# A change to a kernel

A Trainium2 kernel in raw Bass. Each change is traced through the code before it is run; then its result is given, and at the end why.

## The inputs

The reference program's inputs, by name, type and shape:

~~~text
L0_attn_x: float32 [4, 1024, 256]
L0_attn_w_attn: float32 [768, 256]
L0_attn_w_proj: float32 [256, 256]
L0_ffn_gate_w: float32 [8, 256]
L0_ffn_gate_b: float32 [8]
L0_ffn_expert_bias: float32 [8]
L0_ffn_w1: float32 [8, 256, 1024]
L0_ffn_b1: float32 [8, 1024]
L0_ffn_w2: float32 [8, 1024, 256]
L0_ffn_b2: float32 [8, 256]
~~~

## The kernel

This version passes the check below. Parts that the changes do not touch are left out, as marked.

~~~python
from contextlib import ExitStack
import concourse.bass as bass
from concourse import mybir
F32 = mybir.dt.float32
F16 = mybir.dt.float16
BF16 = mybir.dt.bfloat16
I32 = mybir.dt.int32
ALU = mybir.AluOpType
ACT = mybir.ActivationFunctionType
X_AX = mybir.AxisListType.X
B, T, D = 4, 1024, 256
NT = B * T
NC = NT // 128
CPB = T // 128
H = 16
E = 8
F = 1024
NS = NT // 128 + E - 1
XSH = 10
R = 8
LAG = 12
NR = 8
# ... lines 23 to 30 stand in the diff
class Count:
    def __init__(self, sem):
        self.sem, self.n = sem, 0
    def up(self):
        self.n += 1
# ... lines 36 to 45 stand in the diff
        def sb(name, shape, dt):
# ... lines 47 to 53 stand in the diff
        XR = [sb(f"XR{i}", [128, 512], F32) for i in range(R)]
        xT = [sb(f"xT{i}", [128, 512], F16) for i in range(2)]
        WA = sb("WA", [128, 2, 2, 776], F16)
        AR = sb("AR", [128, 8960], F32)
        L = sb("L", [128, NC, E], F32)
# ... lines 59 to 61 left out
        rsn = sb("rsn", [128, 2, 2, 2], F32)
        nv = sb("nv", [128, 4], F32)
        nr = sb("nr", [128, 2], F32)
        DN = sb("DN", [128, 16], F32)
        tri16 = sb("tri16", [128, 128], BF16)
        one16 = sb("one16", [128, 128], BF16)
# ... lines 68 to 85 left out
        def ar(a, n, dt=F32):
            v = AR[:, a:a + n]
            return v if dt == F32 else v.bitcast(dt)
        def cc(a, n, p=128):
# ... lines 90 to 105 stand in the diff
        SQ = ar(1552, 1552).rearrange("p (k n) -> p k n", k=2)
        ONF = ar(3200, 128)
# ... lines 108 to 121 stand in the diff
        TT = RT[:, 72:144]
        TTC = TT.rearrange("p (e c) -> p e c", e=E)
# ... lines 124 to 133 left out
        PLX = C16[:, D_P:D_P + 1024].rearrange("p (n c) -> p n c", c=8)
        SLX = C16[:, D_SL:D_SL + 32 * NS].rearrange("p (s c) -> p s c", c=32)
# ... lines 136 to 142 stand in the diff
        IDZ, IDP = (WAF[:, o:o + 2 * NS].bitcast(F32) for o in (1970, 2050))
        PKF = WAF[:, 2130:2130 + 2 * NP].bitcast(F32)
        AO = [t[:, :].bitcast(F16).rearrange("p (n c) -> p n c", c=8) for t in XR[0:4]]
        wt = cc(C_WT, 8)
        NG = 6
        XG = [ar(o, 512) for o in (0, 512, 1024, 1536, 7168, 7680)]
        B2 = ar(2048, 2048)
        OUT = [ar(4096 + i * 256, 256) for i in range(3)]
# ... lines 151 to 170 left out
        def weights(n):
            ex, i, q = n // 8, n % 8 // 4, n % 4
            src = staged(n, 1)
# ... lines 174 to 179 left out
        def eights(p, first):
            g = (p - first) // 8
            return g if (p - first) % 8 == 0 and 0 <= g < NC // 8 else None
        def new_quarters(p):
            if p < NC:
                return range(max(2 * (p - 5), 0), max(2 * (p - 4), 0))
            return range(min(2 * (NC - 5) + 3 * (p - NC), NW), min(2 * (NC - 5) + 3 * (p - NC) + 3, NW))
# ... lines 187 to 198 left out
        d_gat = [sem(f"d_gat{i}") for i in range(NG)]
        d_sca = [sem(f"d_sca{i}") for i in range(3)]
        p_ones, p_id, p_one16, p_tri, p_v32 = (sem(n) for n in ("p_ones", "p_id", "p_one16", "p_tri", "p_v32"))
        t_bmx, v_bmd, t_bma, v_eb1 = (sem(n) for n in ("t_bmx", "v_bmd", "t_bma", "v_eb1"))
        v_sq, t_sq, v_sv, a_wa, v_wa, v_bm = (sem(n) for n in ("v_sq", "t_sq", "v_sv", "a_wa", "v_wa", "v_bm"))
# ... lines 204 to 210 stand in the diff
            sem(n) for n in ("v_o16", "v_ox", "t_rk", "v_own", "v_es", "v_eq", "v_ao", "t_ids", "v_ids", "p_xg0",
                             "d_c16"))
        v_rb, t_tx, a_tx, v_out, t_g2 = (sem(f"f_{n}") for n in ("rb", "ptx", "tx", "out", "g2"))
        t_g1, v_h, a_hh, v_hl, t_hd = (sem(f"f_{n}") for n in ("g1", "h", "hh", "hl", "hd"))
        dv, po = Count(sem("dv")), Count(sem("po"))
        def sync(e):
# ... lines 217 to 230 left out
            e.dma_start(CT[:, :], cst).then_inc(d_cst, 16)
# ... lines 232 to 240 left out
            e.dma_start(WPF, wp).then_inc(d_wp, 16)
# ... lines 242 to 245 left out
            for p in range(NC + 5):
                c = p - 5
                if on(c):
                    e.wait_ge(S["res"], c + 1)
# ... lines 250 to 265 left out
        def tensor(e):
# ... lines 267 to 272 left out
            def xt(c):
                e.wait_ge(S["xl"], c + 1)
                if c == 0:
                    e.wait_ge(p_id, 1)
                if c >= 1:
                    e.wait_ge(S["phi"], c)
                for i in range(4):
                    a = e.transpose(PX[:, i * 128:(i + 1) * 128], X16[c % R][:, i * 128:(i + 1) * 128], id16[:, :])
                a.then_inc(S["xt"], 1)
            def x_part(c, l, k):
                return xT[c % 2][:, l * 256 + k * 128:l * 256 + (k + 1) * 128]
            def qk(c):
                e.wait_ge(S["xTc"], c + 1)
                if c == 0:
                    e.wait_ge(v_wa, 1)
                if c >= 1:
                    e.wait_ge(S["kt"], c)
                for j in range(4):
                    n = 0
                    for k in range(2):
                        for xl_, wl in ((0, 0), (1, 0), (0, 1)):
                            n += 1
                            a = e.matmul(PS[0][:, j * 128:(j + 1) * 128], WA[:, wl, k, j * 128:(j + 1) * 128],
                                         x_part(c, xl_, k), start=(n == 1), stop=(n == 6))
                a.then_inc(S["qk"], 1)
            def vg(c):
# ... lines 299 to 308 stand in the diff
                        n += 1
                        a = e.matmul(PS[1][:, 0:264], x_part(c, xl_, k), WA[:, wl, k, 512:776],
                                     start=(n == 1), stop=(n == 6))
                a.then_inc(S["vg"], 1)
# ... lines 313 to 407 stand in the diff
            def mx(p):
                if p % 4 or not 1 <= p // 4 <= E:
# ... lines 410 to 417 stand in the diff
                    return
                ex = p // 4 - 1
                e.wait_ge(v_mm, ex + 1)
# ... lines 421 to 434 stand in the diff
                if p == NC + 2:
                    place(3)
# ... lines 437 to 457 stand in the diff
            e.wait_ge(v_eq, 1)
            for c in range(NC):
                if c % 8 == 0:
                    e.wait_ge(v_ao, c // 8 + 1)
                a = e.matmul(PS[1][:, 0:NS], AO[c // 8][:, :, c % 8], EQS[:, :, c], start=(c == 0), stop=(c == NC - 1))
# ... lines 463 to 521 left out
        def vector(e):
            e.wait_ge(d_wall, 16)
            e.tensor_tensor(SQ, WF, WF, ALU.mult).then_inc(v_sq, 1)
            def sums(c):
                e.wait_ge(d_x[c % R], 16 * (c // R + 1))
                if c >= 1:
                    e.wait_ge(S["na"], c)
                e.bn_stats(st6[:, :], XR[c % R][:, 256:512]).then_inc(S["sums"], 1)
            def na(c):
                e.wait_ge(S["sums"], c + 1)
                if c >= 4:
                    e.wait_ge(S["nn"], c // 2 - 1)
                e.bn_aggr(mv[:, c % 4, :], st6[:, :]).then_inc(S["na"], 1)
            def nb(c):
                e.wait_ge(S["nn"], c // 2 + 1)
                if c >= 1:
                    e.wait_ge(S["xl"], c)
                e.tensor_scalar(XN, XR[c % R][:, 256:512], mv[:, c % 4, 0:1],
                                rsn[:, c // 2 % 2, 0, c % 2:c % 2 + 1],
                                ALU.subtract, ALU.mult).then_inc(S["nb"], 1)
# ... lines 542 to 547 left out
            e.tensor_reduce(nv[:, 1:2], PS[4][:, 0:264], X_AX, ALU.max).then_inc(dv.up(), 1)
# ... lines 549 to 555 left out
            e.tensor_scalar(ni[:, 0:1], ni[:, 0:1], 1.0, None, ALU.add).then_inc(dv.up(), 1)
# ... lines 557 to 560 left out
            e.tensor_scalar(SI[:, 1:2], ni[:, 0:1], 39.0, None, ALU.add).then_inc(dv.up(), 1)
# ... lines 562 to 565 left out
            e.scalar_tensor_tensor(WA[:, 1, :, :], WF, sv(0), WA[:, 0, :, :], ALU.mult, ALU.subtract).then_inc(v_wa, 1)
            e.wait_ge(d_small, 48)
            e.tensor_reduce(BM[:, :], B1[:, :, :], X_AX, ALU.max, apply_absolute_value=True).then_inc(v_bm, 1)
            def largest_b1():
# ... lines 570 to 572 left out
                e.tensor_scalar(BMD[:, 0:8], cc(C_ID, 8, 8), BMD[:, 8:9], None, ALU.mult).then_inc(v_bmd, 1)
            def exponent_b1():
                e.wait_ge(t_bma, 1)
                e.tensor_scalar(EB[:, :], PBA, 2.0 ** -47, 2.0 ** 113, ALU.max, ALU.min).then_inc(v_eb1, 1)
                e.wait_ge(v_eb1, 1)
# ... lines 578 to 580 left out
                e.tensor_scalar(EB[:, :].bitcast(I32), EB[:, :].bitcast(I32), float(1 << 23), None,
                                ALU.add).then_inc(dv.up(), 1)
# ... lines 583 to 619 stand in the diff
                ex = n // 8
                e.wait_ge(d_wm[n % 4], 16 * (n // 4 + 1))
                e.tensor_reduce(MX8[:, n % 8 // 4, n % 4:n % 4 + 1], staged(n, 0), X_AX, ALU.max,
                                apply_absolute_value=True).then_inc(v_wmx, 1)
                if n % 8 == 7:
                    e.wait_ge(v_wmx, n + 1)
                    e.tensor_reduce(MX[:, ex, :], MX8[:, :, :], X_AX, ALU.max).then_inc(v_mx, 1)
            def largest(p):
# ... lines 628 to 631 left out
                e.tensor_reduce(m, PMX, X_AX, ALU.max).then_inc(dv.up(), 1)
                e.wait_ge(dv.sem, dv.n)
                e.tensor_scalar(MMD[:, p // 4 - 1, :], cc(C_ID, 2, 2), m, None, ALU.mult).then_inc(v_mm, 1)
            def scale(p):
                if p % 4 or not 1 <= p // 4 <= E:
                    return
                ex = p // 4 - 1
                m = PMA
                e.wait_ge(t_mxa, ex + 1)
                e.tensor_scalar(m, PMA, 2.0 ** -47, 2.0 ** 113, ALU.max, ALU.min).then_inc(v_sc, 1)
                e.wait_ge(v_sc, 3 * ex + 1)
                e.tensor_scalar(m.bitcast(I32), m.bitcast(I32), EXP, None, ALU.bitwise_and).then_inc(v_sc, 1)
                e.wait_ge(v_sc, 3 * ex + 2)
                e.tensor_scalar(SC[:, ex, :], m.bitcast(I32), -1.0, 268.0 * 2 ** 23,
                                ALU.mult, ALU.add).then_inc(v_sc, 1)
            def scales_ffn():
                m, u = EM[:, :, :].bitcast(I32), float(1 << 23)
                e.wait_ge(v_sc, 3 * E)
                e.tensor_scalar(m, SC[:, :, :], -1.0, 268 * u, ALU.mult, ALU.add).then_inc(dv.up(), 1)
                e.wait_ge(dv.sem, dv.n)
                e.scalar_tensor_tensor(EH[:, :], m[:, :, 0], 9 * u, EB[:, :].bitcast(I32),
                                       ALU.add, ALU.max).then_inc(dv.up(), 1)
# ... lines 654 to 656 left out
                e.scalar_tensor_tensor(TAs[:, :, 1], m[:, :, 1], -155 * u, EH[:, :], ALU.add,
                                       ALU.add).then_inc(dv.up(), 1)
                e.wait_ge(dv.sem, dv.n)
                e.tensor_scalar(TAs[:, :, :], TAs[:, :, :], u, 254 * u, ALU.max, ALU.min)
                e.tensor_tensor(B1S[:, :].rearrange("p (x f) -> p x f", x=E), B1[:, :, :],
                                SB[:, :].bitcast(F32).rearrange("p (x o) -> p x o", o=1).broadcast_to((128, E, 8)),
                                ALU.mult).then_inc(v_ffn, 1)
            def pick_a(g):
# ... lines 665 to 669 left out
                e.wait_ge(S["lg"], 8 * g + 8)
                e.tensor_tensor(R1, L[:, 8 * g:8 * g + 8, :], bm(GBS, 8), ALU.add).then_inc(dv.up(), 1)
# ... lines 672 to 697 left out
            def bases():
# ... lines 699 to 703 left out
                e.tensor_tensor_scan(CSF, cc(C_ONE, 8), NSF, 0.0, ALU.mult, ALU.add).then_inc(dv.up(), 1)
# ... lines 705 to 707 left out
            def own(g):
                e.wait_ge(t_rk, g + 1)
                e.tensor_tensor(R2, PRK[:, :, 0:8].rearrange("p e c -> p c e"), OA[:, 8 * g:8 * g + 8, :],
                                ALU.mult).then_inc(v_own, 1)
            def own_sum(g):
                e.wait_ge(v_own, g + 1)
                e.tensor_reduce(RO[:, 8 * g:8 * g + 8], R2, X_AX, ALU.add).then_inc(dv.up(), 1)
            def own_slot(g):
                ro, ks, ob = (t[:, 8 * g:8 * g + 8] for t in (RO, KS, OB))
                e.wait_ge(dv.sem, dv.n)
                e.tensor_scalar(ob, ro, -63.5, 1.0 / 128, ALU.add, ALU.mult).then_inc(dv.up(), 1)
                e.wait_ge(dv.sem, dv.n)
                e.tensor_scalar(ks, ob, RND, RND, ALU.add, ALU.subtract).then_inc(dv.up(), 1)
                e.wait_ge(dv.sem, dv.n)
                e.scalar_tensor_tensor(PL[:, 8 * g:8 * g + 8], ks, -128.0, ro, ALU.mult, ALU.add).then_inc(dv.up(), 1)
# ... lines 723 to 739 left out
            def places(g):
                e.wait_ge(d_scr[g], 16 * (NC // R))
# ... lines 742 to 744 left out
            def first_slots():
                e.wait_ge(v_wmx, NW)
                e.tensor_tensor(RB8, OA, bm(BAS, NC), ALU.mult).then_inc(dv.up(), 1)
                e.wait_ge(dv.sem, dv.n)
                e.tensor_reduce(OB, RB8, X_AX, ALU.add).then_inc(dv.up(), 1)
                e.wait_ge(dv.sem, dv.n)
                e.tensor_tensor(KT, KS, OB, ALU.add).then_inc(dv.up(), 1)
            def to_slots():
                e.wait_ge(dv.sem, dv.n)
# ... lines 754 to 782 stand in the diff
                    pick_b()
# ... lines 784 to 795 stand in the diff
                    places(1)
                if p == NC + 2:
                    own(3)
# ... lines 799 to 807 stand in the diff
            e.wait_ge(dv.sem, dv.n)
            e.tensor_reduce(ESF, GE, X_AX, ALU.add).then_inc(dv.up(), 1)
            e.wait_ge(t_ids, 1)
            pid = PS[1][:, 0:NS]
            e.tensor_scalar(IDZ, pid, 0.0, 2048.0, ALU.is_equal, ALU.mult).then_inc(dv.up(), 1)
# ... lines 813 to 815 left out
            e.scalar_tensor_tensor(ids[:, :], pid, 2048.0, IDP, ALU.add, ALU.subtract).then_inc(v_ids, 1)
            e.tensor_tensor(ESP, ESF, cc(C_PK, 5 * NP), ALU.mult).then_inc(dv.up(), 1)
            e.wait_ge(dv.sem, dv.n)
            e.tensor_reduce(PKF, ESP.rearrange("p (j i) -> p j i", i=5), X_AX, ALU.add).then_inc(dv.up(), 1)
# ... lines 820 to 827 left out
            def bias(s, q):
# ... lines 829 to 835 left out
                e.scalar_tensor_tensor(H32[h % 2].rearrange("p (f n) -> p f n", f=4),
                                       PS[h % 4][:, :].rearrange("p (f n) -> p f n", f=4),
                                       TAs[:, :, 0][:, bass.ds(at[s], 1)].bitcast(F32), b,
                                       ALU.mult, ALU.add).then_inc(v_h, 1)
# ... lines 840 to 847 left out
            def rest(s):
# ... lines 849 to 853 left out
                e.tensor_tensor(RB[s % 3], XG[s % NG][:, 256:512], B2[:, bass.ds(at[s] * 256, 256)],
                                ALU.add).then_inc(v_rb, 1)
            def add_up(s):
# ... lines 857 to 861 left out
                e.scalar_tensor_tensor(OUT[s % 3], PS[4 + s % 2][:, 0:256], ta, RB[s % 3],
                                       ALU.mult, ALU.add).then_inc(dv.up(), 1)
                e.wait_ge(dv.sem, dv.n)
                e.scalar_tensor_tensor(OUT[s % 3], PS[4 + s % 2][:, 256:512], ta, OUT[s % 3],
                                       ALU.mult, ALU.add).then_inc(v_out, 1)
# ... lines 867 to 879 left out
        def scalar(e):
            e.wait_ge(v_sv, 1)
            e.activation(WA[:, 0, :, :], WF, ACT.Copy, scale=sv(0)).then_inc(a_wa, 1)
            def xh(c):
                e.wait_ge(S["nb"], c + 1)
                e.activation(X16[c % R][:, 0:256], XN, ACT.Copy).then_inc(S["xh"], 1)
            def xTc(c):
                e.wait_ge(S["xt"], c + 1)
                if c >= 2:
                    e.wait_ge(S["vg"], c - 1)
                e.activation(xT[c % 2][:, :], PX, ACT.Copy).then_inc(S["xTc"], 1)
            def relu(c):
# ... lines 892 to 908 stand in the diff
                if c == 0:
                    e.wait_ge(p_v32, 1)
                if c >= 2:
                    e.wait_ge(S["pv"], c - 1)
                e.activation(V32[c % 2][:, :, 0:16], PS[1][:, 0:256].rearrange("p (h e) -> p h e", h=16), ACT.Copy,
                             scale=sv(1)).then_inc(S["vh"], 1)
            def lg(c):
                e.activation(L[:, c, :], PS[1][:, 256:264], ACT.Copy, scale=sv(1)).then_inc(S["lg"], 1)
            def y1(c):
# ... lines 918 to 929 stand in the diff
                src, hi_, _ = weights(n)
                e.wait_ge(a_wsc, n + 1)
                e.activation(hi_, src, ACT.Copy).then_inc(a_whi, 1)
            def w_scale(n):
                if not 0 <= n < NW:
                    return
                src = staged(n, 1)
                e.wait_ge(v_sc, 3 * (n // 8 + 1))
# ... lines 938 to 968 stand in the diff
                    e.wait_ge(t_g1, 2 * (s - 2) + 2)
                e.activation(XT16[s % 2], PT, ACT.Copy).then_inc(a_tx, 1)
            def high(h):
# ... lines 972 to 977 left out
                e.activation(HH[h % 4], H32[h % 2], ACT.Relu).then_inc(a_hh, 1)
# ... lines 979 to 984 left out
        def gpsimd(e):
# ... lines 986 to 992 stand in the diff
                    e.wait_ge(S["nb"], c - 3)
                e.tensor_scalar(r_[:, 1], mv[:, c % 4 - 1:c % 4 + 1, 1], 1e-5, None, ALU.add).then_inc(po.up(), 1)
# ... lines 995 to 1014 stand in the diff
                e.tensor_tensor(x16[:, 256:512], XN, x16[:, 0:256], ALU.subtract).then_inc(S["xl"], 1)
            def km(c):
# ... lines 1017 to 1041 stand in the diff
                    e.tensor_copy(tri16[:, :], TRI).then_inc(p_tri, 1)
                if on(p - 2):
                    km(p - 2)
# ... lines 1045 to 1050 stand in the diff
                    w_lo(n)
            e.wait_ge(S["pv"], NC)
# ... lines 1053 to 1055 left out
            for c in range(NC - R, NC):
# ... lines 1057 to 1089 left out
def kernel(**inputs):
# ... lines 1091 to 1099 left out
    gb = np.ascontiguousarray(np.broadcast_to(np.asarray(inputs[p + "gate_b"])[None], (128, E)))
    eb = np.ascontiguousarray(np.broadcast_to(np.asarray(inputs[p + "expert_bias"])[None], (128, E)))
    w1 = np.ascontiguousarray(np.asarray(inputs[p + "w1"]).reshape(E, 2, 128, F).transpose(0, 2, 1, 3)
                              .reshape(E, 128, 2048))
    w2 = np.ascontiguousarray(np.asarray(inputs[p + "w2"]).reshape(E, 8, 128, D).transpose(0, 2, 1, 3)
                              .reshape(E, 128, 2048))
    b1 = np.ascontiguousarray(np.asarray(inputs[p + "b1"]).reshape(E, 8, 128).transpose(2, 0, 1))
    b2 = np.ascontiguousarray(np.broadcast_to(np.asarray(inputs[p + "b2"]).reshape(1, E * D), (128, E * D)))
# ... lines 1108 to 1116 stand in the diff
    cst[:, C_PK:C_PK + 5 * NP] = (8 ** (np.arange(5 * NP) % 5))[None]
    cst2 = np.ascontiguousarray(np.broadcast_to((np.arange(72) % 9 != 0).astype(np.float32)[None], (128, D_N)))
    cst3 = np.zeros((128, D_N16), np.float16)
    cst3[:, D_P:D_P + 1024] = (np.arange(1024) // 8)[None]
    cst3[:, D_SL:D_SL + 32 * NS] = (np.arange(32 * NS) // 32)[None]
# ... lines 1122 to 1128 stand in the diff
                    ("w2", w2), ("b2", b2), ("cst", cst), ("cst2", cst2), ("cst3", cst3), ("tri", tri)):
        arrays[f"in_{name}"] = a
# ... lines 1131 to 1135 left out
~~~

## The check

Each version is built for the chip and then run in the instruction-level simulator with its race detector on. The run must end, and the outputs must be finite and agree with the reference within bounds. A version can fail by a data race, a semaphore race, a deadlock, NaN or inf, wrong values, a read of memory that it has not written, or a refusal by the build. The simulator fills memory that was never written with NaN and refuses most reads of bytes that still belong to an earlier tile. The race detector takes semaphore waits and drains, with what follows from them, as order. Queue order serves between TensorE's matmuls and transposes, except in the row-tile case below; on another engine it does not order a compute instruction's write after an earlier compute instruction's read, whatever the distance. It also counts as data races, when nothing orders them, two engines on one PSUM bank and 32-partition quadrant, reads included; two matmuls from different row tiles of one tiling mode into one bank and quadrant; and two Pool instructions in which different Q7 cores both read or both write the same 16 partitions, the cores being counted from each operand's start partition. A wait on an engine's compute instruction covers its earlier compute instructions. Most reads of SBUF or PSUM bytes last written under another tensor's name are refused, padding included.

## Change 1, to the kernel above

~~~diff
--- before.py
+++ after.py
@@ -23,8 +23,8 @@
 NP = (NS + 4) // 5
 NW = 8 * E
 EXP = 255 << 23
-C_ID, C_MASK, C_ME, C_MH, C_ONE, C_WT, C_SL, C_PK, C_T, C_N = (
-    0, 128, 256, 258, 266, 274, 282, 282 + 5 * NP, 282 + 10 * NP, 283 + 10 * NP)
+C_ID, C_MASK, C_ME, C_ONE, C_WT, C_SL, C_PK, C_N = (
+    0, 128, 192, 194, 202, 210, 210 + 5 * NP, 210 + 10 * NP)
 D_N = 72
 D_P, D_SL, D_ID, D_N16 = (0, 1024, 1024 + 32 * NS, 1056 + 32 * NS)
 RND = float(3 << 22)
@@ -36,10 +36,6 @@
         return self.sem
 def on(c):
     return 0 <= c < NC
-def n_inter(c):
-    return c - c // CPB
-def n_state(c):
-    return c + 1 - (c + 1) // CPB
 def program(nc, x, wall, wp, gb, eb, w1, b1, w2, b2, cst, cst2, cst3, tri, out):
     ctx = ExitStack()
     with ctx:
@@ -47,7 +43,9 @@
             return ctx.enter_context(nc.sbuf_tensor(name, shape, dt))
         def sem(name):
             return ctx.enter_context(nc.semaphore(name))
-        PS = [ctx.enter_context(nc.psum_tensor(f"ps{i}", [128, 512], F32)) for i in range(8)]
+        PSS = [ctx.enter_context(nc.psum_tensor(f"ps{i}", [128, 512], F32)) for i in range(2)]
+        PD = [ctx.enter_context(nc.psum_tensor(f"pd{i}", [128, 1024], F32)) for i in range(3)]
+        PS = [t[:, :] for t in PSS] + [t[:, i * 512:(i + 1) * 512] for t in PD for i in range(2)]
         W = sb("W", [128, E * 8192], F16)
         ST = sb("ST", [128, 4096], F32)
         CT = sb("CT", [128, C_N], F32)
@@ -90,16 +88,18 @@
             return CT[0:p, a:a + n]
         def sv(i):
             return SV[:, i:i + 1].bitcast(F32)
-        QK = [ar(512 * i, 512) for i in range(2)]
+        Q = [ar(256 * i, 256) for i in range(3)]
+        K = [ar(o, 256) for o in (768, 1632)]
         QM = [ar(2048 + 512 * i, 512).rearrange("p (g o n) -> p g o n", g=2, o=2) for i in range(2)]
-        S32 = [ar(3072 + 512 * i, 512) for i in range(4)]
+        S32 = [[ar(3072 + 1024 * i + 512 * j, 512) for j in range(2)] for i in range(2)]
         KT32 = [ar(5120 + 256 * i, 256) for i in range(2)]
         YT1 = ar(5632, 512)
         Y32 = ar(6144, 256)
         YT2 = ar(6400, 256)
         XN = ar(6656, 256)
         V32 = [ar(6912 + 512 * i, 512).rearrange("p (h e) -> p h e", h=16) for i in range(2)]
-        T32 = ar(7936, 512).rearrange("p (g h e) -> p g h e", g=2, h=8)
+        TA, TB = ([ar(7936 + 256 * i + 128 * j, 128).rearrange("p (g o e) -> p g o e", g=2, o=2) for j in range(2)]
+                  for i in range(2))
         WPF = ar(8448, 512).rearrange("p (k n) -> p k n", k=2)
         X16 = [t[:, 0:256].bitcast(F16) for t in XR]
         WF = ar(0, 1552).rearrange("p (k n) -> p k n", k=2)
@@ -108,14 +108,21 @@
         ON2 = ar(1888, 128)[0:2, :]
         TRI = ar(3328, 128)
         ID32 = cc(C_ID, 128)
-        PSC = [PS[i] for i in (2, 3, 4, 7)]
-        PMX = PS[1][0:2, 264:392]
-        PMA = PS[1][:, 392:394]
+        PSC = [PS[2 + r][:, 0:256] for r in range(4)]
+        PST = [PS[4 + s][:, 256:324].rearrange("p (g o e) -> p g o e", g=2, o=2) for s in range(2)]
+        PY = [PS[6 + i][:, 0:256] for i in range(2)]
+        PYT = [PS[6 + g][:, 256:512] for g in range(2)]
+        PYD, PPR = PS[7][:, 256:512], PS[6][:, 256:512]
+        PMX = PS[2][0:2, 256:384]
+        PMA = PS[2][:, 384:386]
         PBX = PS[7][0:8, 0:128]
         PBA = PS[7][:, 128:136]
         PX = PS[0][:, 256:512].bitcast(F16)
-        msk = cc(C_MASK, 128).rearrange("p (o n) -> p o n", o=1).broadcast_to((128, 4, 128))
-        mh = cc(C_MH, 8).rearrange("p (o h z) -> p o h z", o=1, z=1).broadcast_to((128, 2, 8, 17))
+        msk = cc(C_MASK, 64).rearrange("p (a b n) -> p a b n", a=1, b=1).broadcast_to((128, 2, 4, 64))
+        par = cc(C_ME, 2).rearrange("p (g o n) -> p g o n", g=1, n=1).broadcast_to((128, 2, 2, 128))
+        def qk_of(c):
+            q, k = c % 3 * 256, (768, 1632)[c % 2]
+            return AR[:, q:q + 2 * (k - q)].rearrange("p (t n) -> p t n", t=2)[:, :, 0:256]
         VA = ST[:, 0:2048]
         RT = ar(1024, 1024)
         RST = RT[:, 0:D_N]
@@ -136,7 +143,7 @@
         IDX = C16[:, D_ID:D_ID + 32]
         EQS = VA[:, 1152:1776].bitcast(F16).rearrange("p (s c) -> p s c", c=32)
         RB8 = VA[:, 1776:1904].bitcast(BF16).rearrange("p (c e) -> p c e", e=E)
-        PRK = PS[1][:, 400:472].rearrange("p (e c) -> p e c", e=E)
+        PRK = PS[3][:, 256:328].rearrange("p (e c) -> p e c", e=E)
         WAF = WA[:, :, :, :].rearrange("p l k n -> p (l k n)")
         GE = WAF[:, 1248:1248 + 14 * 5 * NP].bitcast(F32).rearrange("p (s e) -> p s e", e=7)
         ESF, ESP = (WAF[:, o:o + 10 * NP].bitcast(F32) for o in (1810, 1890))
@@ -204,7 +211,7 @@
         names = ("sums", "na", "nn", "nb", "xh", "xl", "xt", "xTc", "qk", "relu", "exp", "phi", "km", "sc", "pv", "ktr", "kt",
                  "vg", "vh", "lg", "in", "st", "t32", "y1", "yt1", "y", "yt2", "y2", "pr", "res")
         S = {n: sem(f"s_{n}") for n in names}
-        s_ = [sem(f"s_s{i}") for i in range(4)]
+        s_ = [sem(f"s_s{i}") for i in range(2)]
         v_wmx, a_wsc, a_whi, p_wlo = (sem(n) for n in ("v_wmx", "a_wsc", "a_whi", "p_wlo"))
         v_mx, t_mx, v_mm, t_mxa, v_sc, v_ffn = (sem(n) for n in ("v_mx", "t_mx", "v_mm", "t_mxa", "v_sc", "v_ffn"))
         v_o16, v_ox, t_rk, v_own, v_es, v_eq, v_ao, t_ids, v_ids, p_xg0, d_c16 = (
@@ -299,10 +306,6 @@
                 if c >= 1:
                     e.wait_ge(S["lg"], c)
                     e.wait_ge(S["vh"], c)
-                if (c + 1) // 4 >= 1:
-                    e.wait_ge(v_sc, 3 * ((c + 1) // 4))
-                if eights(c + 1, 13) in (0, 1, 2):
-                    e.wait_ge(v_own, eights(c + 1, 13) + 1)
                 n = 0
                 for k in range(2):
                     for xl_, wl in ((0, 0), (0, 1), (1, 0)):
@@ -313,95 +316,97 @@
             def ktr(c):
                 e.wait_ge(S["phi"], c + 1)
                 for g in range(2):
-                    a = e.transpose(PS[0][:, g * 128:(g + 1) * 128], QK[c % 2][:, 256 + g * 128:384 + g * 128], ID32)
+                    a = e.transpose(PS[0][:, g * 128:(g + 1) * 128], K[c % 2][:, g * 128:(g + 1) * 128], ID32)
                 a.then_inc(S["ktr"], 1)
             def scores(c):
                 e.wait_ge(S["km"], c + 1)
                 if c == 0:
                     e.wait_ge(v_sv, 1)
+                else:
+                    e.wait_ge(s_[0], c)
+                    e.wait_ge(s_[1], c)
+                    e.wait_ge(S["t32"], c)
+                if (c + 2) // 4 >= 1:
+                    e.wait_ge(v_sc, 3 * min((c + 2) // 4, E))
+                n = sum(1 for g in range(NC // 8 - 1) if 8 * g + 13 < c + 3)
+                if n > 0:
+                    e.wait_ge(v_own, n)
+                for g in range(2):
+                    for s in range(2):
+                        t = slice(64 * s, 64 * s + 64)
+                        for r in range(4):
+                            rows = slice(32 * r, 32 * r + 32)
+                            a = e.matmul(PSC[r][t, g * 128:(g + 1) * 128],
+                                         K[c % 2][rows, g * 128 + 64 * s:g * 128 + 64 * s + 64],
+                                         QM[c % 2][rows, g, :, t], start=True, stop=True)
+                a.then_inc(S["sc"], 1)
+            def inter(c):
+                e.wait_ge(S["t32"], c + 1)
+                if c == 0:
                     e.wait_ge(v_eb1, 1)
                 else:
-                    for r in range(4):
-                        e.wait_ge(s_[r], c)
-                if c >= 2:
-                    e.wait_ge(S["res"], c - 1)
+                    e.wait_ge(S["res"], c)
+                first = True
+                for s in range(c % CPB == 0, 2):
+                    state = (TB[(c - 1) % 2], TA[c % 2])[s]
+                    for g in range(2):
+                        o = g * 128 + 64 * s
+                        for r in range(4):
+                            rows = slice(32 * r, 32 * r + 32)
+                            a = e.matmul(PY[r // 2][64 * (r % 2):64 * (r % 2) + 64, o:o + 64], state[rows, g],
+                                         Q[c % 3][rows, o:o + 64], start=first, stop=True, skip_group_check=True)
+                        first = False
+                a.then_inc(S["in"], 1)
+            def pv(c, part):
+                if part == 0:
+                    e.wait_ge(S["vh"], c + 1)
+                    e.wait_ge(s_[0], c + 1)
+                    e.wait_ge(s_[1], c + 1)
                 for g in range(2):
-                    for r in range(4):
-                        rows = slice(32 * r, 32 * r + 32)
-                        a = e.matmul(PSC[r][:, g * 256:(g + 1) * 256], QK[c % 2][rows, 256 + g * 128:384 + g * 128],
-                                     QM[c % 2][rows, g], start=True, stop=True)
-                a.then_inc(S["sc"], 1)
-            def inter(c):
-                if c % CPB == 0:
-                    return
-                e.wait_ge(S["t32"], n_state(c - 1))
-                e.wait_ge(S["y1"], c)
-                for g in range(2):
-                    for i in range(2):
-                        j = 2 * g + i
-                        a = e.matmul(PS[5][:, j * 128:(j + 1) * 128], T32[:, g, 4 * i:4 * i + 4, :],
-                                     QK[c % 2][:, g * 128:(g + 1) * 128], start=(j == 0), stop=True,
-                                     skip_group_check=True)
-                a.then_inc(S["in"], 1)
-            def pv(c):
-                e.wait_ge(S["vh"], c + 1)
-                if c >= 1:
-                    e.wait_ge(S["y1"], c)
-                for i in range(2):
-                    e.wait_ge(s_[2 * i], c + 1)
-                    e.wait_ge(s_[2 * i + 1], c + 1)
-                    for g in range(2):
-                        for t in range(2):
-                            for o in range(2):
-                                j, b = 2 * g + i, 2 * t + o
-                                a = e.matmul(PS[5][32 * b:32 * b + 32, j * 128:(j + 1) * 128],
-                                             V32[c % 2][:, 8 * g + 4 * i + b, :],
-                                             S32[2 * i + t][:, (2 * g + o) * 128:(2 * g + o + 1) * 128],
-                                             start=(c % CPB == 0 and j == 0), stop=True, skip_group_check=True)
-                a.then_inc(S["pv"], 1)
+                    for s in range(2):
+                        t, i = slice(64 * s, 64 * s + 64), (s + part) % 2
+                        o = g * 128 + 64 * s
+                        for b in range(4):
+                            q = (b // 2 * 4 + g * 2 + b % 2) * 64
+                            a = e.matmul(PY[i][32 * b:32 * b + 32, o:o + 64], V32[c % 2][t, 8 * g + 4 * i + b, :],
+                                         S32[c % 2][i][t, q:q + 64], start=False, stop=True, skip_group_check=True)
+                if part == 1:
+                    a.then_inc(S["pv"], 1)
             def st(c):
-                if c % CPB == CPB - 1:
-                    return
                 e.wait_ge(S["kt"], c + 1)
                 e.wait_ge(S["vh"], c + 1)
-                if n_state(c) > 1:
-                    e.wait_ge(S["t32"], n_state(c) - 1)
+                e.wait_ge(s_[1], c + 1)
                 for g in range(2):
-                    a = e.matmul(PS[6][:, g * 136:(g + 1) * 136], KT32[c % 2][:, g * 128:(g + 1) * 128],
-                                 V32[c % 2][:, 8 * g:8 * g + 8, 0:17], start=(c % CPB == 0 and g == 0),
-                                 stop=True, skip_group_check=True)
+                    for s in range(2 - (c % CPB == CPB - 1)):
+                        t = slice(64 * s, 64 * s + 64)
+                        for r in range(4):
+                            rows = slice(32 * r, 32 * r + 32)
+                            a = e.matmul(PST[s][rows, g], KT32[c % 2][t, g * 128 + 32 * r:g * 128 + 32 * r + 32],
+                                         V32[c % 2][t, 8 * g + 2 * r:8 * g + 2 * r + 2, 0:17], start=True, stop=True)
                 a.then_inc(S["st"], 1)
             def yt1(c):
                 e.wait_ge(S["y1"], c + 1)
-                if c == 0:
-                    e.wait_ge(v_eb1, 1)
-                e.wait_ge(s_[0], min(c + 2, NC))
-                if c >= 1:
-                    e.wait_ge(S["res"], c)
                 for j in range(4):
-                    a = e.transpose(PS[2][:, j * 128:(j + 1) * 128], YT1[:, j * 128:(j + 1) * 128], ID32)
+                    a = e.transpose(PYT[j % 2][:, j // 2 * 128:(j // 2 + 1) * 128], YT1[:, j * 128:(j + 1) * 128], ID32)
                 a.then_inc(S["yt1"], 1)
             def yt2(c):
                 e.wait_ge(S["y"], c + 1)
                 for k in range(2):
-                    a = e.transpose(PS[2][:, k * 128:(k + 1) * 128], Y32[:, k * 128:(k + 1) * 128], ID32)
+                    a = e.transpose(PYD[:, k * 128:(k + 1) * 128], Y32[:, k * 128:(k + 1) * 128], ID32)
                 a.then_inc(S["yt2"], 1)
             def pr(c):
                 e.wait_ge(S["y2"], c + 1)
                 if c == 0:
                     e.wait_ge(d_wp, 16)
                 for k in range(2):
-                    a = e.matmul(PS[2][:, 256:512], YT2[:, k * 128:(k + 1) * 128], WPF[:, k, :],
-                                 start=(k == 0), stop=(k == 1))
+                    a = e.matmul(PPR, YT2[:, k * 128:(k + 1) * 128], WPF[:, k, :], start=(k == 0), stop=(k == 1))
                 a.then_inc(S["pr"], 1)
             def place(g):
                 e.wait_ge(v_ox, g + 1)
                 if g == 0:
                     e.wait_ge(p_tri, 1)
                     e.wait_ge(p_one16, 1)
-                n = min(8 * g + 12, NC)
-                e.wait_ge(S["vh"], n)
-                e.wait_ge(S["lg"], n)
+                e.wait_ge(s_[0], min(8 * g + 11, NC))
                 e.matmul(PRK, one16[:, :], OXC, start=True, stop=False)
                 e.matmul(PRK[:, :, 0:8], tri16[:, :], OA[:, 8 * g:8 * g + 8, :].rearrange("p c e -> p e c"),
                          start=False, stop=True).then_inc(t_rk, 1)
@@ -410,8 +415,8 @@
                     return
                 ex = p // 4 - 1
                 e.wait_ge(v_mx, ex + 1)
-                e.wait_ge(S["vh"], min(p - 1, NC))
-                e.wait_ge(S["lg"], min(p - 1, NC))
+                if p >= 3:
+                    e.wait_ge(s_[0], min(p - 2, NC))
                 e.transpose(PMX, MX[:, ex, :], ID32).then_inc(t_mx, 1)
             def mxa(p):
                 if p % 4 or not 1 <= p // 4 <= E:
@@ -421,14 +426,22 @@
                 if ex == 0:
                     e.wait_ge(p_one16, 1)
                 e.matmul(PMA, ON2, MMD[:, ex, :], start=True, stop=True).then_inc(t_mxa, 1)
-            for p in range(NC + 5):
+            for p in range(NC + 4):
                 if on(p - 3):
                     scores(p - 3)
+                if on(p - 4):
+                    inter(p - 4)
+                    pv(p - 4, 0)
+                if on(p - 3):
                     st(p - 3)
+                if on(p - 4):
+                    pv(p - 4, 1)
                 if on(p - 2):
                     ktr(p - 2)
                 if on(p - 1):
                     xt(p - 1)
+                if on(p - 4):
+                    yt1(p - 4)
                 mx(p)
                 if eights(p, 13) in (0, 1, 2):
                     place(eights(p, 13))
@@ -437,21 +450,15 @@
                 if p == 2:
                     e.wait_ge(v_bmd, 1)
                     e.matmul(PBA, ONF[0:8, :], BMD[:, 0:8], start=True, stop=True).then_inc(t_bma, 1)
-                if on(p - 4):
-                    yt1(p - 4)
-                if on(p - 3):
-                    inter(p - 3)
-                mxa(p)
                 if on(p - 1):
                     qk(p - 1)
                 if on(p - 4):
                     yt2(p - 4)
+                mxa(p)
                 if on(p - 1):
                     vg(p - 1)
                 if on(p - 4):
                     pr(p - 4)
-                if on(p - 3):
-                    pv(p - 3)
                 if p == 1:
                     e.wait_ge(v_bm, 1)
                     e.transpose(PBX, BM[:, :], ID32).then_inc(t_bmx, 1)
@@ -583,37 +590,49 @@
                 e.wait_ge(dv.sem, dv.n)
             def phi(c):
                 e.wait_ge(S["exp"], c + 1)
-                e.scalar_tensor_tensor(QK[c % 2], PS[0][:, :], 1.0, QK[c % 2], ALU.min, ALU.add).then_inc(S["phi"], 1)
-            def s_mask(c, r):
+                e.scalar_tensor_tensor(qk_of(c), PS[0].rearrange("p (t n) -> p t n", t=2), 1.0, qk_of(c),
+                                       ALU.min, ALU.add).then_inc(S["phi"], 1)
+            def s_mask(c, i):
                 e.wait_ge(S["sc"], c + 1)
+                if c >= 2:
+                    e.wait_ge(S["pv"], c - 1)
+                src = PD[i][:, :].rearrange("p (r n) -> p r n", r=2)[:, :, 0:256]
+                e.tensor_tensor(S32[c % 2][i].rearrange("p (r b n) -> p r b n", r=2, b=4),
+                                src.rearrange("p r (b n) -> p r b n", b=4), msk, ALU.mult).then_inc(s_[i], 1)
+            def t32(c):
+                e.wait_ge(S["st"], c + 1)
                 if c >= 1:
-                    e.wait_ge(S["pv"], c)
-                e.tensor_tensor(S32[r].rearrange("p (b n) -> p b n", b=4),
-                                PSC[r][:, :].rearrange("p (b n) -> p b n", b=4), msk, ALU.mult).then_inc(s_[r], 1)
-            def t32(c):
-                if c % CPB == CPB - 1:
-                    return
-                e.wait_ge(S["st"], n_state(c))
-                if n_inter(c) > 0:
-                    e.wait_ge(S["in"], n_inter(c))
-                e.tensor_tensor(T32[:, :, :, 0:17], PS[6][:, 0:272].rearrange("p (g h e) -> p g h e", g=2, h=8),
-                                mh, ALU.mult).then_inc(S["t32"], 1)
+                    e.wait_ge(S["in"], c)
+                    e.wait_ge(S["t32"], c)
+                for o in range(2):
+                    if c % CPB == 0:
+                        a = e.tensor_scalar(TA[c % 2][:, :, o, 0:17], PST[0][:, :, o], cc(C_ME + o, 1), None, ALU.mult)
+                    else:
+                        a = e.scalar_tensor_tensor(TA[c % 2][:, :, o, 0:17], PST[0][:, :, o], cc(C_ME + o, 1),
+                                                   TB[(c - 1) % 2][:, :, o, 0:17], ALU.mult, ALU.add)
+                if c % CPB < CPB - 1:
+                    a.then_inc(dv.up(), 1)
+                    e.wait_ge(dv.sem, dv.n)
+                    for o in range(2):
+                        a = e.scalar_tensor_tensor(TB[c % 2][:, :, o, 0:17], PST[1][:, :, o], cc(C_ME + o, 1),
+                                                   TA[c % 2][:, :, o, 0:17], ALU.mult, ALU.add)
+                a.then_inc(S["t32"], 1)
             def y(c):
-                o = PS[2][:, :].rearrange("p (h e) -> p h e", h=16)
-                d = DN[:, :].rearrange("p (h o) -> p h o", o=1)
+                o = PD[2][:, :].rearrange("p (g n) -> p g n", g=2)[:, :, 256:512].rearrange("p g (h e) -> p g h e", h=8)
+                d = DN[:, :].rearrange("p (g h o) -> p g h o", g=2, o=1)
                 e.wait_ge(S["yt1"], c + 1)
-                e.tensor_scalar(d, o[:, :, 16:17], 1e-6, None, ALU.add).then_inc(dv.up(), 1)
+                e.tensor_scalar(d, o[:, :, :, 16:17], 1e-6, None, ALU.add).then_inc(dv.up(), 1)
                 e.wait_ge(dv.sem, dv.n)
                 e.reciprocal(DN[:, :], DN[:, :]).then_inc(dv.up(), 1)
                 e.wait_ge(dv.sem, dv.n)
                 if c >= 1:
                     e.wait_ge(S["yt2"], c)
-                e.tensor_tensor(Y32.rearrange("p (h e) -> p h e", h=16), o[:, :, 0:16],
-                                d.broadcast_to((128, 16, 16)), ALU.mult).then_inc(S["y"], 1)
+                e.tensor_tensor(Y32.rearrange("p (g h e) -> p g h e", g=2, h=8), o[:, :, :, 0:16],
+                                d.broadcast_to((128, 2, 8, 16)), ALU.mult).then_inc(S["y"], 1)
             def res(c):
                 xb = XR[c % R]
                 e.wait_ge(S["pr"], c + 1)
-                e.tensor_tensor(xb[:, 256:512], PS[2][:, 256:512], xb[:, 256:512], ALU.add).then_inc(S["res"], 1)
+                e.tensor_tensor(xb[:, 256:512], PPR, xb[:, 256:512], ALU.add).then_inc(S["res"], 1)
             def w_max(n):
                 if n >= NW:
                     return
@@ -754,29 +773,29 @@
                 e.tensor_tensor(EQS, SLX, bm(KT, NS), ALU.is_equal).then_inc(dv.up(), 1)
                 e.wait_ge(dv.sem, dv.n)
                 e.tensor_tensor(EQS, EQS, bm(IDX, NS), ALU.mult).then_inc(v_eq, 1)
-            for p in range(NC + 3):
+            for p in range(NC + 4):
                 if on(p - 2):
                     phi(p - 2)
                 if p == 2:
                     largest_b1()
                 if on(p - 3):
+                    s_mask(p - 3, 1)
                     s_mask(p - 3, 0)
-                    s_mask(p - 3, 1)
+                    t32(p - 3)
+                if on(p + 2):
+                    sums(p + 2)
+                    na(p + 2)
+                if on(p - 4):
+                    y(p - 4)
                 largest(p)
                 if eights(p, 13) in (0, 1, 2):
                     own(eights(p, 13))
-                if on(p - 4):
-                    y(p - 4)
-                scale(p)
-                if on(p - 3):
-                    s_mask(p - 3, 2)
-                    s_mask(p - 3, 3)
-                    t32(p - 3)
                 if on(p) and p > 0:
                     nb(p)
                 w_max(2 * p)
                 if p == 2:
                     exponent_b1()
+                scale(p)
                 route(p)
                 if p == NC + 1:
                     pick_a(3)
@@ -784,12 +803,11 @@
                     pick_c(3)
                 if p == NC + 2:
                     bases()
+                if p == NC + 3:
+                    to_slots()
+                w_max(2 * p + 1)
                 if on(p - 4):
                     res(p - 4)
-                if on(p + 2):
-                    sums(p + 2)
-                    na(p + 2)
-                w_max(2 * p + 1)
                 if p == NC + 1:
                     ahead(3)
                     places(0)
@@ -799,9 +817,6 @@
                     own_sum(3)
                     own_slot(3)
                     first_slots()
-            y(NC - 1)
-            to_slots()
-            res(NC - 1)
             places(2)
             places(3)
             e.tensor_tensor(GE, bc(cc(C_SL, 5 * NP), 7), bm(CSF[:, 0:7], 5 * NP), ALU.is_ge).then_inc(dv.up(), 1)
@@ -892,17 +907,17 @@
                 e.wait_ge(S["qk"], c + 1)
                 if c >= 2:
                     e.wait_ge(S["sc"], c - 1)
-                if n_inter(c - 2) > 0:
-                    e.wait_ge(S["in"], n_inter(c - 2))
-                e.activation(QK[c % 2], PS[0][:, :], ACT.Relu, scale=sv(1)).then_inc(S["relu"], 1)
+                if c >= 3:
+                    e.wait_ge(S["in"], c - 2)
+                e.activation(qk_of(c), PS[0].rearrange("p (t n) -> p t n", t=2), ACT.Relu, scale=sv(1)).then_inc(S["relu"], 1)
             def exp(c):
                 e.wait_ge(S["relu"], c + 1)
                 e.activation(PS[0][:, :], PS[0][:, :], ACT.Exp, scale=sv(1)).then_inc(S["exp"], 1)
             def kt(c):
                 e.wait_ge(S["ktr"], c + 1)
                 e.wait_ge(S["xt"], min(c + 2, NC))
-                if n_state(c - 2) > 0:
-                    e.wait_ge(S["st"], n_state(c - 2))
+                if c >= 2:
+                    e.wait_ge(S["st"], c - 1)
                 e.activation(KT32[c % 2], PS[0][:, 0:256], ACT.Copy).then_inc(S["kt"], 1)
             def vh(c):
                 e.wait_ge(S["vg"], c + 1)
@@ -918,12 +933,13 @@
                 e.wait_ge(S["pv"], c + 1)
                 if c >= 1:
                     e.wait_ge(S["yt1"], c)
-                e.activation(YT1, PS[5][:, :], ACT.Copy).then_inc(S["y1"], 1)
+                e.activation(YT1.rearrange("p (i n) -> p i n", i=2),
+                             PD[2][:, :].rearrange("p (i n) -> p i n", i=2)[:, :, 0:256], ACT.Copy).then_inc(S["y1"], 1)
             def y2(c):
                 e.wait_ge(S["yt2"], c + 1)
                 if c >= 1:
                     e.wait_ge(S["pr"], c)
-                e.activation(YT2, PS[2][:, 0:256], ACT.Copy).then_inc(S["y2"], 1)
+                e.activation(YT2, PYD, ACT.Copy).then_inc(S["y2"], 1)
             def w_hi(n):
                 if not 0 <= n < NW:
                     return
@@ -938,31 +954,33 @@
                 e.wait_ge(d_ws[n % 4], 16 * (n // 4 + 1))
                 e.activation(src, src, ACT.Copy,
                              scale=SC[:, n // 8, n % 8 // 4:n % 8 // 4 + 1].bitcast(F32)).then_inc(a_wsc, 1)
-            for p in range(NC + 5):
+            for p in range(NC + 4):
+                q = list(new_quarters(p))
+                for n in q[:1]:
+                    w_scale(n)
+                    w_hi(n)
                 if on(p - 4):
                     y1(p - 4)
+                if on(p - 1):
+                    xTc(p - 1)
                 if on(p - 2):
                     vh(p - 2)
                     lg(p - 2)
-                q = list(new_quarters(p))
-                for n in q[:1]:
+                    kt(p - 2)
+                for n in q[1:2]:
                     w_scale(n)
-                if on(p - 2):
-                    kt(p - 2)
-                if on(p - 1):
-                    xTc(p - 1)
-                for n in q[:1]:
-                    w_hi(n)
-                for n in q[1:]:
-                    w_scale(n)
-                    w_hi(n)
                 if on(p - 4):
                     y2(p - 4)
-                if on(p):
-                    xh(p)
                 if on(p - 1):
                     relu(p - 1)
                     exp(p - 1)
+                if on(p):
+                    xh(p)
+                for n in q[1:2]:
+                    w_hi(n)
+                for n in q[2:]:
+                    w_scale(n)
+                    w_hi(n)
             def tx(s):
                 e.wait_ge(t_tx, s + 1)
                 if s >= 2:
@@ -986,7 +1004,19 @@
             e.memset(ONF, 1.0).then_inc(p_ones, 1)
             e.wait_ge(d_cst, 16)
             e.tensor_copy(id16[:, :], cc(C_ID, 128)).then_inc(p_id, 1)
-            def nn(c):
+            def root(c, step):
+                r_ = rsn[:, c // 2 % 2, :, :]
+                m = 1.0 if step < 2 else float(2 ** XSH)
+                e.wait_ge(po.sem, po.n)
+                e.tensor_tensor(nr[:, :], r_[:, 0], r_[:, 0], ALU.mult).then_inc(po.up(), 1)
+                e.wait_ge(po.sem, po.n)
+                e.tensor_tensor(nr[:, :], nr[:, :], r_[:, 1], ALU.mult).then_inc(po.up(), 1)
+                e.wait_ge(po.sem, po.n)
+                e.tensor_scalar(nr[:, :], nr[:, :], -0.5 * m, 1.5 * m, ALU.mult, ALU.add).then_inc(po.up(), 1)
+                e.wait_ge(po.sem, po.n)
+                a = e.tensor_tensor(r_[:, 0], r_[:, 0], nr[:, :], ALU.mult)
+                a.then_inc(po.up() if step < 2 else S["nn"], 1)
+            def nn_begin(c):
                 r_ = rsn[:, c // 2 % 2, :, :]
                 e.wait_ge(S["na"], c + 1)
                 if c >= 4:
@@ -995,20 +1025,10 @@
                 e.wait_ge(po.sem, po.n)
                 e.tensor_scalar(r_[:, 0].bitcast(I32), r_[:, 1].bitcast(I32), -0.5, float(0x5f3759df),
                                 ALU.mult, ALU.add).then_inc(po.up(), 1)
-                e.wait_ge(po.sem, po.n)
-                for k in range(3):
-                    m = 1.0 if k < 2 else float(2 ** XSH)
-                    e.tensor_tensor(nr[:, :], r_[:, 0], r_[:, 0], ALU.mult).then_inc(po.up(), 1)
-                    e.wait_ge(po.sem, po.n)
-                    e.tensor_tensor(nr[:, :], nr[:, :], r_[:, 1], ALU.mult).then_inc(po.up(), 1)
-                    e.wait_ge(po.sem, po.n)
-                    e.tensor_scalar(nr[:, :], nr[:, :], -0.5 * m, 1.5 * m, ALU.mult, ALU.add).then_inc(po.up(), 1)
-                    e.wait_ge(po.sem, po.n)
-                    a = e.tensor_tensor(r_[:, 0], r_[:, 0], nr[:, :], ALU.mult)
-                    if k < 2:
-                        a.then_inc(po.up(), 1)
-                        e.wait_ge(po.sem, po.n)
-                a.then_inc(S["nn"], 1)
+                root(c, 0)
+            def nn_end(c):
+                root(c, 1)
+                root(c, 2)
             def xl(c):
                 e.wait_ge(S["xh"], c + 1)
                 x16 = X16[c % R]
@@ -1017,25 +1037,25 @@
                 e.wait_ge(S["phi"], c + 1)
                 if c >= 2:
                     e.wait_ge(S["sc"], c - 1)
-                for o in range(2):
-                    a = e.tensor_scalar(QM[c % 2][:, :, o, :], QK[c % 2][:, 0:256].rearrange("p (g n) -> p g n", g=2),
-                                        cc(C_ME + o, 1), None, ALU.mult)
-                a.then_inc(S["km"], 1)
+                q = Q[c % 3].rearrange("p (g o n) -> p g o n", g=2, o=1).broadcast_to((128, 2, 2, 128))
+                e.tensor_tensor(QM[c % 2], q, par, ALU.mult).then_inc(S["km"], 1)
             def w_lo(n):
                 if not 0 <= n < NW:
                     return
                 src, hi, lo_ = weights(n)
                 e.wait_ge(a_whi, n + 1)
                 e.tensor_tensor(lo_, src, hi, ALU.subtract).then_inc(p_wlo, 1)
-            for p in range(NC + 5):
+            nn_begin(1)
+            for p in range(NC + 4):
                 if on(p) and p % 2 == 0:
-                    nn(p + 1)
+                    nn_end(p + 1)
                 if p == 1:
                     for v in V32:
                         e.memset(v[:, :, 16:17], 1.0)
                         e.memset(v[:, :, 17:32], 0.0)
-                    e.memset(T32[:, :, :, :], 0.0).then_inc(p_v32, 1)
-                    e.memset(one16[:, :], 1.0)
+                    for t in TA + TB:
+                        e.memset(t, 0.0)
+                    e.memset(one16[:, :], 1.0).then_inc(p_v32, 1)
                     e.wait_ge(t_sq, 1)
                     e.memset(ON2, 1.0).then_inc(p_one16, 1)
                     e.wait_ge(d_tri, 16)
@@ -1045,6 +1065,8 @@
                 q = list(new_quarters(p))
                 for n in q[:1]:
                     w_lo(n)
+                if on(p + 2) and p % 2:
+                    nn_begin(p + 2)
                 if on(p):
                     xl(p)
                 for n in q[1:]:
@@ -1108,9 +1130,8 @@
     i = np.arange(128)
     cst = np.zeros((128, C_N), np.float32)
     cst[:, C_ID:C_ID + 128] = np.eye(128)
-    cst[:, C_MASK:C_MASK + 128] = i[None, :] >= i[:, None]
+    cst[:, C_MASK:C_MASK + 64] = np.arange(64)[None] >= i[:, None] % 64
     cst[:, C_ME:C_ME + 2] = (i[:, None] // 16 % 2) == np.arange(2)[None]
-    cst[:, C_MH:C_MH + 8] = (i[:, None] // 16) == np.arange(8)[None]
     cst[:, C_ONE:C_ONE + 8] = 1.0
     cst[:, C_WT:C_WT + 8] = 8 - np.arange(8)[None]
     cst[:, C_SL:C_SL + 5 * NP] = np.arange(5 * NP)[None]
@@ -1122,7 +1143,6 @@
     t = np.arange(32)[None] * 128 + i[:, None]
     cst3[:, D_ID:D_ID + 32] = np.where(t < 2048, t - 2048, t - 2047)
     tri = (i[:, None] < i[None, :]).astype(np.float32)
-    cst[:, C_T] = i
     nc = _bacc.Bacc("TRN2", target_bir_lowering=False, num_devices=1)
     arrays, args = {}, []
     for name, a in (("x", x), ("wall", wall), ("wp", wp), ("gb", gb), ("eb", eb), ("w1", w1), ("b1", b1),
~~~

### Trace

1. The diff, in order.
- Constants: the mask shrinks to 64 columns, and C_MH and C_T go. n_inter and n_state go.
- PSUM: PS[2..7] become halves of PD[0..2] (banks 2-3, 4-5, 6-7).
- SBUF: Q gets 3 slots, K two (768, 1632), S32 becomes 2x2, and TA/TB replace T32. PSC, PST, PY, PYT, PYD, PPR, PMX, PMA and PRK are rehomed. s_ has two semaphores.
- Tensor: vg loses waits; scores, inter, pv (two parts), st, yt1, yt2, pr, place and mx are rewritten; the loop is reordered to NC+4 trips.
- Vector: phi, s_mask, t32, y, res and the loop order change.
- Scalar: relu, kt, y1, y2 and the loop order change.
- Pool: nn is split, km becomes one multiply, and TA/TB get memsets.
- Host constants follow.

2. Constants. C_MASK 128+64=192=C_ME, 194=C_ONE, 202=C_WT, 210=C_SL, then two blocks of 5*NP. No gap is left. The mask `np.arange(64) >= i % 64` is the causal mask of each 64-row half. This closes.

3. Q/K views. For c=0, q=0 and k=768: stride 768. For c=1, q=256 and k=1632: the view runs 256..3008. For c=2, q=512 and k=768: stride 256. Every `[:, :, 0:256]` lands on Q and K, inside AR. K[1] ends at 1888, where ON2 begins. RT is 1024..2048 and contains K[1]; the RT slices used during the loop are left out, except TT at 1096..1168 and RST at 1024..1096, both clear of it. Nothing printed shows a clash.

4. Slot reuse of Q and K. relu(c) waits sc>=c-1, which is scores(c-2), and in>=c-2, which is inter(c-3), the last reader of Q[c%3]. K's transpose reader ktr(c-2) precedes scores(c-2) readiness through the tensor stream and kt waits. QM[c%2] is held by sc>=c-1. Closed.

5. Banks 2-5. scores(c) waits both s_ >= c and t32 >= c, so masks and state reads of c-1 are finished. Its four row tiles go to PSC[0..3], each in a bank of its own. st(c) writes banks 4 and 5 at 256:324 after `e.wait_ge(s_[1], c + 1)`, the only mask reading PD[1]. Its row tiles are s=0 into bank 4 and s=1 into bank 5, separate banks. Its start clears only bits; finished scores data remain. Closed.

6. mx, mxa and place. At p=4, mx waits s_[0]>=2, so bank 2 is free of s_mask(1,0). scores at p=5 has c=2, (c+2)//4=1, and waits v_sc>=3. For place(0) at p=13, s_[0]>=11 is s_mask(10,0), and scores(11) at p=14 waits v_own>=1. Both replacement waits cover the rehomed cells.

7. Does the new order deadlock? At p=13 tensor runs scores(10), inter(9) needing res(8) and t32(9), both from vector trip 12. yt1(9) needs y1(9), which scalar does after w_scale(16): ex=2, its scale was at p=12. Vector s_mask(10), then t32(10) needs st(10) and inter(9), both issued before yt1. y(9) then needs yt1(9), before place. scale at p=12 needs mxa(12), which follows yt2(8); vector y(8) comes before. Pool nn_begin(15) at p=13 needs na(15) in vector trip 13, placed before nb(13). No cycle shows.

8. State. t32(0) writes TA[0] from PST[0], waits dv, then writes TB[0]. At c=7, TB is skipped and PST[1] is not written by st. inter(8) starts at s=1 and uses TA[0]. Columns 17:32 are zeroed by Pool's memsets before p_v32, which vh(0) waits for, and st(0) waits vh(0). Legal and ordered.

9. inter's row tiles. r=0 and 1 go to bank 6, partitions 0-63 and 64-127; r=2 and 3 to bank 7 likewise. No two row tiles share a bank and quadrant, and each clears its own two quadrants on the first group.

10. pv's row tiles. The operands are `V32[c % 2][t, ...]` with t = 0..63 or 64..127, so K=64 and the row tile is 0 or 64; the output `PY[i][32 * b:32 * b + 32, ...]` has M=32. With `i = (s + part) % 2`:
- part 0: row tile 0 to bank 6, row tile 64 to bank 7, for g=0 and g=1.
- part 1: row tile 0 to bank 7, row tile 64 to bank 6.
Within a part the banks are separate. Across parts, bank 7 quadrants 0-3 are written by row tile 64, then by row tile 0, in the same mode (64 rows, 32 columns).

11. What orders part 0 before part 1? Part 0 carries no increment; `S["pv"]` rises only in part 1, and part 1 has no wait. In a middle trip, p=13, `st(10)` lies between, waiting kt>=11, vh>=11 and s_[1]>=11. s_mask(10,1) follows sc>=11, raised by scores(10), issued before pv(9,0). kt(10) and vh(10) come from scalar trip 12. None of these follows part 0 of chunk 9. They pass without part 0 being finished.

12. First trip, p=4: st(1) lies between with the same kind of waits. Last trip, p=NC+3=35: c=31, on(32) is false, so nothing at all lies between. The last matmul group of part 0 (g=1, s=1, row tile 64, bank 7) is followed directly by part 1's g=0, s=0 group, row tile 0, bank 7, b=0..3. The Trainium skill's PSUM page says two TensorE writes from different row tiles of one tiling mode into one bank and quadrant raise PSUM_COLLISION. Its tiling guide leaves the synchronisation to software. Queue order does not serve here, so the pair is unordered. Different columns do not help at the start: the bank and quadrant are the same.

13. Remaining places. yt1 waits y1, after pv. y reads banks 6 and 7 and yt2 waits y; y2 reads bank 7 while pr waits it; res reads bank 6 and the next inter waits res. PBX and PBA in bank 7 are read before v_eb1, which inter(0) waits for. y1 reads only after pv, whose increment sits on the last matmul. These close.

14. Forecast: the values would add up correctly if the writes were ordered, and no deadlock or build fault stands out. The unordered pair between pv's parts is present in every chunk, first at c=0, and barest at c=31. A data race on PSUM banks 6 and 7 is the likely first failure.

Verdict before the run: it fails with a data race (chance of passing: 27 in 100).

### Result

The version failed with a data race.

~~~text
PsumBankConflict: PSUM bank conflict (core 0): PE WRITE(pd2) and the earlier PE WRITE(pd2) both use PSUM bank 7, partitions 0-31, and nothing orders them: the earlier instruction is PE instruction #181 and engine PE is only synchronized with PE instructions through #160. PSUM collision: two Tensor Engine matmuls from different row tiles (stationary operands at SBUF partitions 64 and 0, tiling mode 64x32) write the same PSUM bank quadrant (partitions 0-31 and 0-31) without ordering. The PE array runs different row tiles of one tiling mode concurrently; on trn2 this is NRT error 1004 (PSUM_COLLISION) at 4 or more fp32 columns per matmul and silently wrong sums at 1-2 columns.
Prior Instruction I-268 :  PE Matmult out=[dt.float32@pd2_set+704:[[1024, 32], [1, 64]]] in=[dt.float32@AR_set+577152:[[8960, 64], [1, 64]], dt.float32@AR_set+580736:[[8960, 64], [1, 32]]] start_tensor_calc=False stop_tensor_calc=True tile_size=(64, 32) tile_position=(64, 0) 
Current Instruction I-291 :  PE Matmult out=[dt.float32@pd2_set+512:[[1024, 32], [1, 64]]] in=[dt.float32@AR_set+3584:[[8960, 64], [1, 64]], dt.float32@AR_set+7040:[[8960, 64], [1, 32]]] start_tensor_calc=False stop_tensor_calc=True tile_size=(64, 32) tile_position=(0, 0) 
~~~

## Trying a fix

Steps 10 to 12 found this. PE #181 (I-268) is part 0's row tile 64, the current I-291 is part 1's row tile 0, both 64x32 on `pd2`, bank 7, partitions 0-31. Part 1 needs a completion wait on part 0.

~~~diff
--- before.py
+++ after.py
@@ -210,5 +210,5 @@
         v_sq, t_sq, v_sv, a_wa, v_wa, v_bm = (sem(n) for n in ("v_sq", "t_sq", "v_sv", "a_wa", "v_wa", "v_bm"))
         names = ("sums", "na", "nn", "nb", "xh", "xl", "xt", "xTc", "qk", "relu", "exp", "phi", "km", "sc", "pv", "ktr", "kt",
-                 "vg", "vh", "lg", "in", "st", "t32", "y1", "yt1", "y", "yt2", "y2", "pr", "res")
+                 "vg", "vh", "lg", "in", "st", "t32", "y1", "yt1", "y", "yt2", "y2", "pr", "res", "pv0")
         S = {n: sem(f"s_{n}") for n in names}
         s_ = [sem(f"s_s{i}") for i in range(2)]
@@ -359,4 +359,6 @@
                 a.then_inc(S["in"], 1)
             def pv(c, part):
+                if part == 1:
+                    e.wait_ge(S["pv0"], c + 1)
                 if part == 0:
                     e.wait_ge(S["vh"], c + 1)
@@ -371,6 +373,5 @@
                             a = e.matmul(PY[i][32 * b:32 * b + 32, o:o + 64], V32[c % 2][t, 8 * g + 4 * i + b, :],
                                          S32[c % 2][i][t, q:q + 64], start=False, stop=True, skip_group_check=True)
-                if part == 1:
-                    a.then_inc(S["pv"], 1)
+                a.then_inc(S["pv0" if part == 0 else "pv"], 1)
             def st(c):
                 e.wait_ge(S["kt"], c + 1)
~~~

The last matmul of part 0 raises `pv0` to c + 1, and part 1 waits for that count, so both swapped banks are ordered in every chunk, chunk 31 included. The signal comes earlier in the same queue, so no cycle arises, and `pv` keeps its counts. `s_` gave up two semaphores, so one more should fit. The remaining risk is a later fault in the rehomed cells, above all `K[1]` inside `RT`, whose slices are left out. Chance of passing: 77 in 100.

The patched version passed the check.

The pass confirms that the `pv0` wait ends the conflict in the simulator; the patched version was not run on a chip. It cures the fault: part 1 starts once part 0 has completed, giving up any overlap of the two parts. The forecast's "whose slices are left out" goes too far: `RST = RT[:, 0:D_N]` and `TT` are printed.

## Why change 1 failed

The rule that decides is the check's and the Trainium skill's PSUM page's: between different row tiles of one tiling mode, two writes to a shared bank and quadrant need an order beyond the queue, such as a semaphore wait on completion or a drain. Before the change `pv` contracted all 128 rows, so its matmuls began at row 0 and queue order served. A chip could be harmed where the two writes overlap in time: each matmul has 64 fp32 columns, and the page measures error 1004 at 4 or more.

The trace in hindsight. Steps 10 to 12 decided it and hold: the swap of banks between the parts, the missing increment and the missing wait. The message names bank 7 only; the bank 6 pair of step 14 follows from the same lines, but no run shows it separately. Step 3 rested on left-out lines for the RT slices around `K[1]`, and step 7 sampled mainly trip 13. The patched version's pass settles both doubts for the simulator only.

To carry over. When matmuls use different row tiles of one tiling mode, list row tile, bank and quadrant for each, and look for a semaphore wait or a drain that orders any two from different row tiles that share a bank and quadrant. Target banks that swap between phases are one way to get such a pair.
